# A change to a kernel

A Trainium2 kernel in raw Bass. Each change is traced through the code before it is run; then its result is given, and at the end why.

## The inputs

The reference program's inputs, by name, type and shape:

~~~text
L0_attn_embeddings: float32 [8, 512, 128]
L0_attn_Wq: float32 [16, 128, 8]
L0_attn_bq: float32 [16, 8]
L0_attn_Wk: float32 [16, 128, 8]
L0_attn_bk: float32 [16, 8]
L0_attn_Wv: float32 [16, 128, 8]
L0_attn_bv: float32 [16, 8]
L0_attn_Wo: float32 [128, 128]
L0_attn_bo: float32 [128]
L0_ffn_gate_w: float32 [8, 128]
L0_ffn_gate_b: float32 [8]
L0_ffn_w1: float32 [8, 128, 176]
L0_ffn_b1: float32 [8, 176]
L0_ffn_w3: float32 [8, 128, 176]
L0_ffn_b3: float32 [8, 176]
L0_ffn_w2: float32 [8, 176, 128]
L0_ffn_b2: float32 [8, 128]
L0_ffn_sw1: float32 [128, 176]
L0_ffn_sb1: float32 [176]
L0_ffn_sw3: float32 [128, 176]
L0_ffn_sb3: float32 [176]
L0_ffn_sw2: float32 [176, 128]
L0_ffn_sb2: float32 [128]
L0_c: float32 [8, 128]
L0_wmod: float32 [128, 768]
L1_attn_W_qkv: float32 [128, 384]
L1_attn_b_qkv: float32 [384]
L1_attn_W_proj: float32 [128, 128]
L1_attn_b_proj: float32 [128]
L1_ffn_W_fc: float32 [512, 128]
L1_ffn_W_proj: float32 [128, 512]
L1_c: float32 [8, 128]
L1_wmod: float32 [128, 768]
~~~

## The kernel

This version passes the check below. Parts that the changes do not touch are left out, as marked.

~~~python
from contextlib import ExitStack
import concourse.bass as bass
from concourse import mybir
F32 = mybir.dt.float32
F32R = mybir.dt.float32r
BF16 = mybir.dt.bfloat16
U32 = mybir.dt.uint32
ALU = mybir.AluOpType
ACT = mybir.ActivationFunctionType
AX = mybir.AxisListType
P = 128
NBATCH, SEQ, D = 8, 512, 128
HEADS, DK = 16, 8
# ... lines 14 to 16 left out
EPS = 1e-5
EXPERTS, HID = 8, 176
ROUTE_STEPS = 14
ALL_EXP = EXPERTS + 1
SHARED = -(-HID // P)
ROUTED = EXPERTS * HID // P
HTILES = SHARED + ROUTED
HPAD = HTILES * P
HID_END = HID - P
RW_AT = 64
# ... lines 27 to 33 stand in the diff
CH_SA, CH_CA, CH_GA, CH_SB, CH_CB, CH_GB = range(6)
Q_PARTS = (0, 0, 1, 1, 0, 2)
K_PARTS = (0, 1, 0, 1, 2, 0)
ROWS_H = 64
ROWS_M = 62
R_SHIFT = 62
ALIBI_SHIFT = 40.0
DENS = 1
VW = 32
def offsets(*widths):
# ... lines 44 to 52 left out
def experts_of(j):
    cuts = sorted({j * P, (j + 1) * P} | {e * HID for e in range(EXPERTS) if j * P < e * HID < (j + 1) * P})
    return [(a // HID, a - j * P, z - j * P) for a, z in zip(cuts, cuts[1:])]
# ... lines 56 to 61 left out
def semaphores(nc, ctx, phase, names):
    return {n: ctx.enter_context(nc.semaphore(f"{phase}_{n}")) for n in names.split()}
# ... lines 64 to 67 left out
def setup_phase(nc, dram, sb):
    x, ident = sb["x"], sb["ident"]
    with ExitStack() as ctx:
        def tile(name, shape, dt=F32):
            return ctx.enter_context(nc.sbuf_tensor(name, shape, dt))
        cT = tile("cT", [P, 2, NBATCH])
        half = tile("c_tanh", [P, 2, NBATCH])
# ... lines 75 to 80 left out
        ps = ctx.enter_context(nc.psum_tensor("setup_ps", [P, 3, 512], F32))
        fb = ctx.enter_context(nc.psum_tensor("setup_front", [P, 4, 512], F32))
        s = semaphores(nc, ctx, "su", "c x0 wmod columns load zero ident tanh sil mm mods scaled chain vp bop")
        front = sb["at"][0]
        s["apart"] = sb["apart"]
        block = ctx.enter_context(nc.Block())
        @block.sync
        def _(sp):
# ... lines 89 to 98 left out
            sp.dma_start(sb["rows"][:], dram["rows"].partition_broadcast(P)).then_inc(s["load"], 16)
# ... lines 100 to 103 left out
            sp.wait_ge(s["load"], 16)
        @block.gpsimd
        def _(g):
# ... lines 107 to 117 left out
            g.wait_ge(front["s_read"], 2)
            front_split(g, sb, front, "q", 0)
        @block.scalar
        def _(a):
            a.wait_ge(s["c"], 16)
            nc.scalar.activation(half[:], cT[:], ACT.Tanh, scale=0.5).then_inc(s["tanh"], 1)
# ... lines 124 to 135 left out
        def _(t):
# ... lines 137 to 159 left out
            t.wait_ge(front["s_read"], 1)
# ... lines 161 to 171 left out
        def _(v):
# ... lines 173 to 182 left out
            v.scalar_tensor_tensor(sil2[:], half[:], 1.0, cT[:], ALU.add, ALU.mult).then_inc(s["chain"], 1)
# ... lines 184 to 207 left out
            v.wait_ge(s["load"], 16)
# ... lines 209 to 213 left out
            v.wait_ge(front["s_read"], 3)
            v.wait_ge(front["r"], 1)
            v.tensor_tensor(full[:], full[:], parts["k0"][:], ALU.subtract).then_inc(front["r"], 1)
# ... lines 217 to 221 left out
            v.tensor_tensor(parts["k2"][:], full[:], parts["k1"][:], ALU.subtract).then_inc(front["p2"], 1)
# ... lines 223 to 226 left out
def finish_gather(sp, sb, s, b):
    sp.wait_ge(s["oev"], GROUPS * (b + 1))
    if b > 0:
        sp.wait_ge(s["ctx"], b)
# ... lines 231 to 247 left out
def finish_context(v, sb, s, b):
    v.wait_ge(s["gath"], 16 * (b + 1))
    v.wait_ge(s["dden"], 16 * GROUP * (b + 1))
    v.tensor_tensor(sb["ctxT"][:], sb["ctxN"][:], sb["denB"][:], ALU.mult).then_inc(s["ctx"], 1)
# ... lines 252 to 260 left out
def finish_project(pe, sb, s, b, bank):
    pe.wait_ge(s["ctx"], b + 1)
    pe.wait_ge(s["wog"], 2 * (b + 1))
    for t in range(TILES):
        last = pe.matmul(bank[:, t * P:(t + 1) * P], sb["ctxT"][:, t * P:(t + 1) * P], sb["wog"][:],
                         start=True, stop=True)
    return last
def finish_add(v, sb, s, b, bank):
    xb = sb["x"][:, b * SEQ:(b + 1) * SEQ]
    v.tensor_tensor(xb, xb, bank, ALU.add).then_inc(s["xup"], 1)
# ... lines 271 to 274 left out
        last = v.bn_stats(sb["st"][:, t, :], sb["x"][:, n * SEQ + t * P:n * SEQ + (t + 1) * P])
# ... lines 276 to 279 left out
        last = v.bn_aggr(sb["mv"][:, t, :], sb["st"][:, t, :])
# ... lines 281 to 290 left out
        last = p.tensor_scalar(sb["xn"][:, t, :], sb["x"][:, n * SEQ + t * P:n * SEQ + (t + 1) * P],
                               sb["nmean"][:, t:t + 1], sb["rstd"][:, t:t + 1], ALU.add, ALU.mult)
# ... lines 293 to 296 left out
        last = pe.transpose(out[:, t * P:(t + 1) * P], sb["xn"][:, t, :], sb["ident"][:])
    last.then_inc(s["s_fill"], 1)
def front_project(pe, sb, s, layer, which, out):
    w, hT = sb[f"wqkv{layer}"], sb["hT"]
    if which == "v":
        for t in range(TILES):
            last = pe.matmul(out[:, t * P:(t + 1) * P], hT[:, t * P:(t + 1) * P], w[:, 2 * D:3 * D],
                             start=True, stop=True)
    else:
        last = pe.matmul(out, w[:, 0:D] if which == "q" else w[:, D:2 * D], hT[:], start=True, stop=True)
    last.then_inc(s["s_fill"], 1)
def front_hT(nc, sb, s, layer, n, src):
    nc.scalar.activation(sb["hT"][:], src, ACT.Identity, bias=sb["mods"][:, layer, 0, n:n + 1],
                         scale=sb["mods"][:, layer, 1, n:n + 1]).then_inc(s["s_read"], 1)
def front_qk(nc, sb, s, layer, which, src):
# ... lines 312 to 314 left out
    nc.scalar.activation(sb["full"][which][:], src, ACT.Identity, bias=bias).then_inc(s["s_read"], 1)
def front_v(nc, sb, s, n, src):
    nc.scalar.activation(sb["VP"][:, n % 2, :, :, 0::VW // DK], src.rearrange("p (t h d) -> p t h d", t=TILES, h=HEADS),
                         ACT.Copy).then_inc(s["s_read"], 1)
def front_split(p, sb, s, which, n):
    full, parts = sb["full"][which], sb["parts"]
    k = 2 * n + (1 if which == "q" else 2)
    p.tensor_tensor(full[:], full[:], parts[f"{which}0"][:], ALU.subtract).then_inc(s["r"], 1)
# ... lines 323 to 325 left out
    p.tensor_tensor(parts[f"{which}2"][:], full[:], parts[f"{which}1"][:], ALU.subtract).then_inc(s["p2"], 1)
def front_rows(sp, dram, sb, layer, half, sem):
    for r in range(2):
        sp.dma_start(sb["QP"][6 + r::DK, half], dram[f"spareq{layer}"][r]).then_inc(sem, 16)
        sp.dma_start(sb["KP"][6 + r::DK, half], dram[f"sparek{layer}"][r]).then_inc(sem, 16)
def front_stack(sp, sb, s, which, n, read, parts=(0, 1, 2)):
    k = 2 * n + (1 + which)
    for part in parts:
        if part == 0:
            sp.wait_ge(s["s_read"], read)
# ... lines 336 to 343 left out
def lead_scores(pe, sb, s, m, out):
# ... lines 345 to 350 left out
    else:
        pe.wait_ge(s["m_read"], m)
    for c in range(2):
        p0 = ROWS_H * c
        last = pe.matmul(out[:, c, :], sb["QP"][p0:p0 + ROWS_M, 0, 2 * G + a, qt * P:(qt + 1) * P],
                         sb["KP"][p0:p0 + ROWS_M, 0, 2 * G + a, :], start=True, stop=True)
    last.then_inc(s["m_fill"], 1)
def lead_reduce(v, sb, s, m, src):
    G, t = divmod(m, 2 * TILES)
    v.wait_ge(s["m_fill"], m + 1)
    v.tensor_reduce(sb["mx"][:, G % 2, :, t % 2, t // 2], src, AX.X, ALU.max).then_inc(s["m_read"], 1)
def group_shifts(p, sb, s, G, shift):
# ... lines 363 to 367 left out
    p.tensor_tensor(nmx[:, G % 2, 1, :], nm32[:, G % 2, :], nmx[:, G % 2, 0, :], ALU.subtract).then_inc(s["nmx"], 1)
# ... lines 369 to 373 left out
def scaled_values(p, sb, s, n, read):
    p.wait_ge(s["s_read"], read)
    cols = sb["VD"][:, n % 2, :, :, 0::VW // DK]
    p.tensor_tensor(cols, sb["VP"][:, n % 2, 0:TILES - 1, :, 0::VW // DK],
                    sb["decay"][:].unsqueeze(1).unsqueeze(3).to_broadcast([P, TILES - 1, HEADS, DK]),
                    ALU.mult).then_inc(s["vd"], 1)
def attention_phase(nc, dram, sb, layer):
    causal = layer == 0
# ... lines 382 to 384 left out
    with ExitStack() as ctx:
        def tile(name, shape, dt=F32):
            return ctx.enter_context(nc.sbuf_tensor(f"{ph}_{name}", shape, dt))
        if causal:
            E0 = tile("E0", [P, 2, GROUP, SEQ])
            E13 = tile("E13", [P, 2, GROUP, SEQ])
            E2 = tile("E2", [P, 2, 2, SEQ])
            maskq, maskk = sb["maskq"], sb["maskk"]
        else:
            E = tile("E", [P, TILES, GROUP, SEQ])
            VD, factor, decay = sb["VD"], sb["factor"], sb["decay"]
# ... lines 396 to 402 stand in the diff
        mrow = [s[f"rows{g}"] for g in range(GROUPS)]
        block = ctx.enter_context(nc.Block())
        last_b = NBATCH - 1
        ALLG = NBATCH * GROUPS
        BPG = 6 if causal else 8
        LEAD = 11 if causal else LEAD1
        START = -LEAD if causal else 0
        BPB = BPG * GROUPS
        BEATS = BPB * NBATCH
# ... lines 412 to 421 left out
        END = BEATS + OEV_AT - BPG + 1
        NEXT_FILLS = {(6, 16): "eln", (6, 20): "elog", (7, 10): "erw"} if causal else {(6, 20): "sln"}
# ... lines 424 to 428 left out
        def slots_S(beat):
            if not 0 <= beat < BEATS:
# ... lines 431 to 457 left out
        s_slot, m_slot = {}, {}
        for name in (("ln", 0), ("q", 0), ("k", 0), ("v", 0)):
            s_slot[name] = len(s_slot)
        if not causal:
            s_slot[("max", 0)] = len(s_slot)
            for m in range(LEAD):
                m_slot[("max",) + divmod(m, BPG)] = m
        for beat in range(START, END):
            for name in slots_S(beat) + fills(beat):
                s_slot[name] = len(s_slot)
            if m_of(beat) is not None:
                m_slot[("max",) + m_of(beat)] = len(m_slot)
            if out_of(beat) is not None:
                m_slot[("out", out_of(beat))] = len(m_slot)
        def done_S(b):
            G = GROUPS * (b + 1) - 1
            return s_slot[("exp", G, BPG - 1, 1)] + 1
        @block.tensor
        def _(pe):
            def open_S(name):
                n = s_slot[name]
                if n >= 3:
                    pe.wait_ge(s["s_read"], n - 2)
                return Sb[:, n % 3, :]
            def open_M(name):
                n = m_slot[name]
                if n >= 2:
                    pe.wait_ge(s["m_read"], n - 1)
                return Mb[:, 2 * (n % 2):2 * (n % 2) + 2, :]
# ... lines 487 to 489 left out
            def project(which, n):
                out = open_S((which, n))
                pe.wait_ge(s["s_read"], s_slot[("ln", n)] + 1)
# ... lines 493 to 498 left out
            def max_score(G, t):
# ... lines 500 to 517 left out
                elif t < 4:
                    qt = 3 - t // 2
                    for c in range(2):
                        rows = slice(ROWS_H * c, ROWS_H * (c + 1))
# ... lines 522 to 525 left out
                else:
                    qt = 5 - t
                    w = (qt + 1) * P
                    for c in range(2):
                        rows = slice(ROWS_H * c, ROWS_H * (c + 1))
# ... lines 531 to 556 left out
            def weights_of(b, G, kt, i, lo):
                h = GROUP * (G % GROUPS) + i
                if not causal and lo >= (kt + 1) * P:
                    return VD[:, b % 2, kt, h, :]
                return VP[:, b % 2, kt, h, :]
            def values(G, off):
                b = G // GROUPS
                for kt, lo, hi in CHUNKS[off]:
                    pe.wait_ge(s["diag"], UNITS * G + UNIT_OF[kt] + 1)
                    if kt == 0 and lo == 0:
                        if G > 0:
                            pe.wait_ge(s["oev"], G)
                        if G % GROUPS == 0:
                            pe.wait_ge(s["s_read"], s_slot[("v", b)] + 1)
# ... lines 571 to 573 left out
                    spans = [(lo, cut), (cut, hi)] if not causal and lo < cut < hi else [(lo, hi)]
                    for q0, q1 in spans:
                        for i in range(GROUP):
# ... lines 577 to 586 left out
                            last = pe.matmul(Ob[VW * i:VW * (i + 1), 0, q0:q1], weights_of(b, G, kt, i, q0), moving,
                                             start=(kt == 0 and q0 == 0), stop=False, skip_group_check=True)
                    last.then_inc(s["pv"], 1)
            def start_spikes():
                out = open_S(("sln", 0))
                pe.wait_ge(spk["norm"], 1)
# ... lines 593 to 595 left out
            def start_experts(name):
                out = open_S((name, 0))
                if name == "eln":
                    pe.wait_ge(ex["norm"], 1)
                    for t in range(TILES):
                        last = pe.transpose(out[:, t * P:(t + 1) * P], sb["xn"][:, t, :], sb["ident"][:])
                elif name == "elog":
                    pe.wait_ge(s["s_read"], s_slot[("eln", 0)] + 1)
                    for t in range(TILES):
                        last = pe.matmul(out[:, t * EXPERTS:(t + 1) * EXPERTS], sb["hT"][:, t * P:(t + 1) * P],
                                         sb["gate_w"][:], start=True, stop=True)
                else:
                    pe.wait_ge(ex["ch"], ROUTE_STEPS)
# ... lines 609 to 614 left out
            for beat in range(START, END):
# ... lines 616 to 625 left out
                for G, off in zip(*chunks(beat)):
                    values(G, off)
                for name in fills(beat):
                    if name[0] == "max":
                        if not causal:
                            max_T(name[1])
                    elif name[0] == "ln":
                        norm_T(name[1])
                    elif name[0][0] == "e":
                        start_experts(name[0])
                    elif name[0] == "sln":
                        start_spikes()
                    else:
# ... lines 639 to 644 stand in the diff
                n = s_slot[name]
                a.wait_ge(s["s_fill"], n + 1)
                return Sb[:, n % 3, :]
            def read_hT(n):
                src = filled(("ln", n))
                front_hT(nc, sb, s, layer, n, src)
            def read_qk(which, n):
                src = filled((which, n))
                if n > 0:
# ... lines 654 to 660 left out
            def shift_rows(G):
# ... lines 662 to 664 left out
                nc.scalar.activation(nrow[:, G % 2, :], src[0:32, 0:P // 2].bitcast(BF16), ACT.Copy)\
                  .then_inc(s["s_read"], 1)
            def exp(G, t, c):
# ... lines 668 to 678 left out
                nc.scalar.activation(dst, src, ACT.Exp).then_inc(s["s_read"], 1)
            def start_spikes():
                src = filled(("sln", 0))
                nc.scalar.activation(sb["hT"][:], src, ACT.Identity, bias=sb["mods"][:, 1, 2, 0:1],
                                     scale=sb["mods"][:, 1, 3, 0:1]).then_inc(s["s_read"], 1)
            def start_experts(name):
                src = filled((name, 0))
                if name == "eln":
                    nc.scalar.activation(sb["hT"][:], src, ACT.Identity, bias=sb["mods"][:, 0, 2, 0:1],
                                         scale=sb["mods"][:, 0, 3, 0:1]).then_inc(s["s_read"], 1)
                elif name == "elog":
                    nc.scalar.activation(sb["route"]["raw"][:], src[:, 0:TILES * EXPERTS].rearrange("p (t e) -> p t e", t=TILES),
                                         ACT.Copy).then_inc(s["s_read"], 1)
                else:
                    a.wait_ge(ex["zero"], 1)
                    nc.scalar.activation(sb["hs"][RW_AT:RW_AT + ALL_EXP, 0, 1, :], src[0:ALL_EXP, :], ACT.Copy)\
                      .then_inc(s["s_read"], 1)
            def read_O(G):
# ... lines 697 to 701 left out
                nc.scalar.activation(Oev[:, g, :], Ob[:, 0, :], ACT.Copy).then_inc(s["oev"], 1)
            for beat in range(START, END):
# ... lines 704 to 712 left out
                if causal and beat % BPB == 12 and 1 <= beat // BPB <= 3:
                    w, src = ((sb["w_raw"]["w1"], "w1"), (sb["w_raw"]["w3"], "w3"), (sb["w2"], "w2"))[beat // BPB - 1]
                    a.dma_start(w[:], dram[src]).then_inc(sb["experts_loaded"], 16)
                if causal and divmod(beat, BPB) == (4, 12):
                    a.wait_ge(sb["experts_loaded"], 48)
                    nc.scalar.activation(sb["hi"]["w3"][:], sb["w_raw"]["w3"][:], ACT.Copy).then_inc(ex["hi3"], 1)
                if causal and divmod(beat, BPB) == (7, 1):
                    route_exp(nc, a, sb, ex, 0)
                for name in fills(beat):
# ... lines 722 to 730 left out
                    elif name[0] == "sln":
# ... lines 732 to 735 left out
        def _(v):
            def reduce_max(G, t):
                n = m_slot[("max", G, t)]
# ... lines 739 to 741 left out
                src = Mb[:, 2 * (n % 2):2 * (n % 2) + 2, :]
                if not causal:
                    v.tensor_reduce(mx[:, G % 2, :, t % 2, t // 2], src, AX.X, ALU.max).then_inc(s["m_read"], 1)
                elif t < 4:
                    qt = 3 - t // 2
                    v.tensor_reduce(mx[:, G % 2, :, t % 2, qt], src[:, :, 0:(qt + 1) * P], AX.X, ALU.max)\
                     .then_inc(s["m_read"], 1)
                else:
                    qt = 5 - t
                    v.tensor_reduce(mx[:, G % 2, :, :, qt],
                                    src[:, :, 0:2 * (qt + 1) * P].rearrange("p c (a w) -> p c a w", a=2),
                                    AX.X, ALU.max).then_inc(s["m_read"], 1)
            def add_out(b):
                n = m_slot[("out", b)]
                v.wait_ge(s["m_fill"], n + 1)
                finish_add(v, sb, s, b, Mb[:, 2 * (n % 2), :])
                v.wait_ge(s["xup"], b + 1)
                v.sem_inc(s["m_read"], 1)
            for beat in range(START, END):
# ... lines 761 to 771 left out
                        v.wait_ge(sb["x_rest"], 16)
                    front_stats(v, sb, s, n + 2)
                if at == LN_AT - 6 and 2 <= n + 2 <= last_b:
                    front_aggregate(v, sb, s, n + 2)
                if causal and (n, at) == (4, 3):
                    v.wait_ge(sb["experts_loaded"], 48)
                    v.tensor_scalar(sb["hi"]["w1"][:], sb["w_raw"]["w1"][:], 1.0, None, ALU.mult).then_inc(ex["hi1"], 1)
                if causal and (n, at) == (4, 15):
                    v.wait_ge(ex["hi1"], 1)
                    v.tensor_tensor(sb["lo"]["w1"][:], sb["w_raw"]["w1"][:], sb["hi"]["w1"][:].bitcast(F32), ALU.subtract)\
# ... lines 782 to 788 stand in the diff
                    v.wait_ge(s["s_fill"], s_slot[("ln", last_b)] + 1)
                    expert_normalise(v, sb, ex, 0)
                if causal and (n, at) == (6, 23):
                    v.wait_ge(s["s_read"], s_slot[("elog", 0)] + 1)
                    route_shift(v, sb, ex, 0, sb["route"]["raw"][:])
                if causal and (n, at) == (7, 3):
                    route_softmax(v, sb, ex, 0)
                if causal and (n, at) == (7, 5):
                    route_top(v, sb, ex, 0)
                if causal and (n, at) == (7, 7):
                    route_weights(v, sb, ex, 0)
                if not causal and (n, at) == (6, 12):
                    v.wait_ge(s["norm"], NBATCH)
                    spike_stats(v, sb, spk, 0)
                if not causal and (n, at) == (6, 16):
                    v.wait_ge(s["s_fill"], s_slot[("ln", last_b)] + 1)
                    spike_normalise(v, sb, spk, 0)
                if not causal and (n, at) == (7, 2):
                    spike_stats(v, sb, spk, 1)
                if not causal and (n, at) == (7, 6):
                    v.wait_ge(s["s_fill"], s_slot[("sln", 0)] + 1)
                    spike_normalise(v, sb, spk, 1)
                if at == RECIP_AT and 1 <= n <= last_b:
                    finish_recip(v, sb, s, n - 1)
                if not causal and (n, at) == (1, CTX_AT):
                    v.wait_ge(ex["xup"], NBATCH)
# ... lines 815 to 817 left out
        def _(p):
            def normalise(n):
                if n > 0:
                    p.wait_ge(s["s_fill"], s_slot[("ln", n - 1)] + 1)
                front_normalise(p, sb, s, n)
            def split(which, n):
                p.wait_ge(s["s_read"], s_slot[(which, n)] + 1)
                front_split(p, sb, s, which, n)
            def shifts(G):
                p.wait_ge(s["m_read"], m_slot[("max", G, BPG - 1)] + 1)
                if G >= 2:
                    p.wait_ge(s["s_fill"], s_slot[("max", G - 2)] + 1)
                group_shifts(p, sb, s, G, SHIFT)
            def decayed(n):
                scaled_values(p, sb, s, n, s_slot[("v", n)] + 1)
            def diagonal(G, u):
                if not causal:
                    p.wait_ge(s["s_read"], s_slot[("exp", G, 2 * u + 1, 1)] + 1)
# ... lines 836 to 840 left out
                p.wait_ge(s["s_read"], s_slot[("exp", G, 2 * u + 1, 1)] + 1)
# ... lines 842 to 851 left out
            for beat in range(START, END + 2):
# ... lines 853 to 863 left out
                if not causal and beat == 0:
                    xb = sb["x"][:, last_b * SEQ:]
                    p.wait_ge(ex["t1"], NBATCH)
                    p.tensor_tensor(xb, xb, sb["ctxT"][:], ALU.add).then_inc(ex["xup"], 1)
# ... lines 868 to 879 left out
                if not causal and (n, at) in ((6, 13), (7, 3)):
                    spike_powers(p, sb, spk, n - 6)
                if causal and (n, at) == (6, 6):
                    p.memset(sb["hs"][:, :, 1, :], 0.0).then_inc(ex["zero"], 1)
                if causal and (n, at) == (6, 12):
                    expert_powers(p, sb, ex, 0)
                if causal and (n, at) == (6, 18):
                    p.wait_ge(s["s_read"], s_slot[("eln", 0)] + 1)
                    expert_split(p, sb, ex, 0, sb["h_hi0"][:], sb["h_lo0"][:])
# ... lines 889 to 895 left out
        def _(sp):
            def stack(n, which):
                if n >= 2:
                    sp.wait_ge(s["s_fill"], done_S(n - 2))
                front_stack(sp, sb, s, which, n, s_slot[("qk"[which], n)] + 1)
            def send_rows(G):
                sp.wait_ge(s["s_read"], s_slot[("max", G)] + 1)
# ... lines 903 to 908 left out
            for b in range(NBATCH):
# ... lines 910 to 923 left out
                if b == 0 and not causal:
                    for name in ("wfc", "wproj"):
                        sp.dma_start(sb[name][:], dram[name]).then_inc(spk["load"], 16)
# ... lines 927 to 941 left out
            if causal:
                sp.wait_ge(s["s_read"], s_slot[("erw", 0)] + 1)
                sp.dma_start(sb["rw_dram"][0], sb["hs"][RW_AT:RW_AT + EXPERTS, 0, 1, :]).then_inc(ex["rwd"], 16)
# ... lines 945 to 947 left out
        last = v.bn_stats(r["st"][:, t, :], sb["x"][:, bn * SEQ + t * P:bn * SEQ + (t + 1) * P])
# ... lines 949 to 951 left out
        last = v.bn_aggr(r["mv"][:, t, :], r["st"][:, t, :])
# ... lines 953 to 958 left out
def expert_normalise(v, sb, s, bn):
    v.wait_ge(s["rstd"], bn + 1)
    for t in range(TILES):
        last = v.tensor_scalar(sb["xn"][:, t, :], sb["x"][:, bn * SEQ + t * P:bn * SEQ + (t + 1) * P],
                               sb["route"]["mv"][:, t, 0:1], sb["route"]["rstd"][:, t:t + 1], ALU.subtract, ALU.mult)
    last.then_inc(s["norm"], 1)
def expert_split(p, sb, s, bn, h_hi, h_lo):
    p.tensor_scalar(h_hi, sb["hT"][:], 1.0, 0.0, ALU.mult, ALU.add).then_inc(s["hhi"], 1)
    p.wait_ge(s["hhi"], bn + 1)
    p.tensor_tensor(h_lo, sb["hT"][:], h_hi.bitcast(F32), ALU.subtract).then_inc(s["hlo"], 1)
# ... lines 969 to 971 left out
def route_shift(v, sb, s, bn, logits):
# ... lines 973 to 976 left out
    route_step(v, s, bn, 2, v.tensor_tensor(r["lg"][:], logits, each(r["top"][:], EXPERTS), ALU.subtract))
def route_exp(nc, a, sb, s, bn):
    a.wait_ge(s["ch"], ROUTE_STEPS * bn + 2)
    nc.scalar.activation(sb["route"]["ex"][:], sb["route"]["lg"][:], ACT.Exp).then_inc(s["exp"], 1)
def route_softmax(v, sb, s, bn):
    r = sb["route"]
    v.wait_ge(s["exp"], bn + 1)
    route_step(v, s, bn, 3, v.tensor_reduce(r["sm"][:], r["ex"][:], AX.X, ALU.add))
    route_step(v, s, bn, 4, v.reciprocal(r["rs"][:], r["sm"][:]))
    route_step(v, s, bn, 5, v.tensor_tensor(r["sc"][:], r["ex"][:], each(r["rs"][:], EXPERTS), ALU.mult))
# ... lines 987 to 990 left out
        last = v.max(r["m8"][:, t, :], r["bi"][:, t, :])
    route_step(v, s, bn, 7, last)
    for t in range(TILES):
        last = v.max_index(r["i8"][:, t, :], r["m8"][:, t, :], r["bi"][:, t, :])
    route_step(v, s, bn, 8, last)
def route_weights(v, sb, s, bn):
    r = sb["route"]
    def chosen(k):
        return r["i8f"][:, :, k:k + 1].to_broadcast([P, TILES, EXPERTS])
    numbers = both(sb["iota8"][:], TILES)
    route_step(v, s, bn, 9, v.tensor_copy(r["i8f"][:], r["i8"][:]))
    route_step(v, s, bn, 10, v.tensor_tensor(r["k1"][:], numbers, chosen(0), ALU.is_equal))
    route_step(v, s, bn, 11, v.tensor_tensor(r["k2"][:], numbers, chosen(1), ALU.is_equal))
# ... lines 1004 to 1009 stand in the diff
    with ExitStack() as ctx:
        def tile(name, shape, dt=F32):
            return ctx.enter_context(nc.sbuf_tensor(f"ex_{name}", shape, dt))
        hi, lo, w2, hs, rw = sb["hi"], sb["lo"], sb["w2"], sb["hs"], sb["route"]["rw"]
        xn, hT = sb["xn"], sb["hT"]
        h_hi = [sb["h_hi0"], tile("h_hi1", [P, SEQ], F32R)]
        h_lo = [sb["h_lo0"], tile("h_lo1", [P, SEQ], F32R)]
        R = tile("R", [P, RING, SEQ])
        up3 = tile("up3", [P, 2, SEQ])
        z = tile("z", [P, 2, SEQ])
        th = tile("th", [P, 2, SEQ])
        hh = tile("hh", [P, 2, SEQ])
        t1 = tile("t1", [P, SEQ])
# ... lines 1023 to 1029 stand in the diff
        block = ctx.enter_context(nc.Block())
        N = HTILES
        last_b = NBATCH - 1
        def is_int(b, k):
            return isinstance(b, int) and b == k
        LN, LOGITS, RW = range(3)
        def batches(body):
            for b in range(NBATCH):
                body(b, b % 2)
        @block.sync
        def _(sp):
            def send_weights(bn, half):
# ... lines 1042 to 1044 left out
                sp.dma_start(sb["rw_dram"][half], hs[RW_AT:RW_AT + EXPERTS, half, 1, :]).then_inc(s["rwd"], 16)
            def spread_weights(bn, half, tiles):
                sp.wait_ge(s["rwd"], 16 * (bn + 1))
                for j in tiles:
# ... lines 1049 to 1051 left out
                    for e, p0, p1 in experts_of(j):
                        sp.dma_start(R[p0:p1, r % RING, :], sb["rw_dram"][half, e:e + 1, :].partition_broadcast(p1 - p0))\
# ... lines 1054 to 1069 left out
            sp.wait_ge(nx["s_read"], 5)
            group_rows(sp, sb, nx, 0)
        @block.gpsimd
        def _(p):
            def split(bn, half):
                if bn >= 2:
                    p.wait_ge(s["up"], N * bn - N)
                p.wait_ge(s["hT"], bn + 1)
                expert_split(p, sb, s, bn, h_hi[half][:], h_lo[half][:])
# ... lines 1079 to 1082 left out
            def body(b, half):
                if not is_int(b, last_b):
                    expert_powers(p, sb, s, b + 1)
                    split(b + 1, 1 - half)
# ... lines 1087 to 1093 left out
                if b == 2:
                    p.wait_ge(nx["table"], 32)
                    p.wait_ge(nx["vdz"], 1)
                    for half in range(2):
                        p.tensor_scalar(sb["VD"][:, half, :, :, DENS],
# ... lines 1099 to 1102 left out
                if b == FRONT_AT:
                    for i, which in enumerate("qk"):
                        p.wait_ge(nx["s_read"], 2 + i)
                        front_split(p, front, nx, which, 0)
                if b == last_b:
# ... lines 1108 to 1110 left out
                    p.wait_ge(nx["m_read"], 2 * TILES)
# ... lines 1112 to 1114 left out
        def _(a):
            def read_hT(bn):
                a.wait_ge(s["fill"], 3 * bn + (LN + 1))
                if not is_int(bn, 0):
                    a.wait_ge(s["hlo"], bn)
                nc.scalar.activation(hT[:], Tb[:, 0, :], ACT.Identity, bias=mods[:, 0, 2, bass.ds(bn, 1)],
                                     scale=mods[:, 0, 3, bass.ds(bn, 1)]).then_inc(s["hT"], 1)
                a.wait_ge(s["hT"], bn + 1)
                a.sem_inc(s["free"], 1)
            def read_rw(bn, half):
# ... lines 1125 to 1128 left out
                nc.scalar.activation(hs[RW_AT:RW_AT + ALL_EXP, half, 1, :], Tb[0:ALL_EXP, 0, :], ACT.Copy)\
# ... lines 1130 to 1132 left out
            def up_bias(b, j, n):
                q = (13 * (n % 2) + j) % 2
                a.wait_ge(s["up"], N * b + (j + 1))
                if not (is_int(b, 0) and j < 2):
                    a.wait_ge(s["z"], N * b + (j - 1))
                if j == 1:
                    rows = slice(RW_AT, RW_AT + HID_END)
                    nc.scalar.activation(up3[0:HID_END, q, :], Ab[rows, q, :], ACT.Identity, bias=b3[rows, j:j + 1])\
                      .then_inc(s["u3"], 1)
                    return
                nc.scalar.activation(up3[:, q, :], Bb[:, q, :], ACT.Identity, bias=b3[:, j:j + 1]).then_inc(s["u3"], 1)
# ... lines 1144 to 1157 left out
            def start_next(step):
                src = Fb[:, 0, :]
# ... lines 1160 to 1166 left out
            def shift_rows():
                a.wait_ge(nx["s_fill"], 5)
                nc.scalar.activation(sb["nrow"][:, 0, :], Tb[0:32, 0, 0:P // 2].bitcast(BF16), ACT.Copy)\
                  .then_inc(nx["s_read"], 1)
            def body(b, half):
                for j in range(N):
                    up_bias(b, j, half)
# ... lines 1174 to 1177 left out
                    if not is_int(b, last_b):
# ... lines 1179 to 1182 left out
                        if j == 11:
                            read_rw(b + 1, 1 - half)
                    silu(b, j, half)
            a.sem_inc(s["hT"], 1)
# ... lines 1187 to 1189 left out
        def _(v):
            def logits_of(bn):
                v.wait_ge(s["fill"], 3 * bn + (LOGITS + 1))
                return Tb[:, 0, 0:TILES * EXPERTS].rearrange("p (t e) -> p t e", t=TILES)
            def product(b, j, n):
# ... lines 1195 to 1199 left out
                v.scalar_tensor_tensor(z[0:rows, q, :], Ab[0:rows, q, :], b1[0:rows, j:j + 1], up3[0:rows, q, :],
# ... lines 1201 to 1209 left out
            def gated(b, t1):
# ... lines 1211 to 1213 left out
                v.tensor_tensor(t1[:].rearrange("p (t d) -> p t d", t=TILES),
                                Yb[:, 0, :].rearrange("p (t d) -> p t d", t=TILES),
                                gate[:, bass.ds(b, 1), :].to_broadcast([P, TILES, P]), ALU.mult).then_inc(s["t1"], 1)
            def body(b, half):
                for j in range(N):
                    product(b, j, half)
# ... lines 1220 to 1225 left out
                    if is_int(b, 0) and j == 7:
                        v.wait_ge(s["proj"], 1)
                        finish_add(v, sb, at, last_b, Fb[:, 0, :])
# ... lines 1229 to 1233 left out
                    if not is_int(b, last_b):
# ... lines 1235 to 1238 left out
                        if j == 2:
                            v.wait_ge(s["hT"], b + 1)
# ... lines 1241 to 1251 left out
                    if lead in LEAD_AT:
                        lead_reduce(v, sb, nx, LEAD_AT.index(lead), Fb[:])
                    if j >= SHARED:
                        hidden(b, j, half)
# ... lines 1256 to 1258 left out
        def _(pe):
            def norm_T(bn):
# ... lines 1261 to 1263 left out
                for t in range(TILES):
                    last = pe.transpose(Tb[:, 0, t * P:(t + 1) * P], xn[:, t, :], ident[:])
                last.then_inc(s["fill"], 1)
            def logits(bn):
                pe.wait_ge(s["free"], 3 * bn + LOGITS)
                pe.wait_ge(s["hT"], bn + 1)
                for t in range(TILES):
                    last = pe.matmul(Tb[:, 0, t * EXPERTS:(t + 1) * EXPERTS], hT[:, t * P:(t + 1) * P], gate_w[:],
                                     start=True, stop=True)
                last.then_inc(s["fill"], 1)
            def rw_T(bn):
                pe.wait_ge(s["free"], 3 * bn + RW)
                pe.wait_ge(s["ch"], ROUTE_STEPS * (bn + 1))
                for t in range(TILES):
                    last = pe.transpose(Tb[0:ALL_EXP, 0, t * P:(t + 1) * P], rw[:, t, :], ident[:])
                last.then_inc(s["fill"], 1)
            def up(b, j, half):
                q = (13 * half + j) % 2
                if j == 0:
# ... lines 1283 to 1294 stand in the diff
                    if j == 0 and not is_int(b, 0):
                        pe.wait_ge(s["t1"], b)
                    if j == 1:
                        pe.wait_ge(s["rwT"], b + 1)
                    hidden = hs[:, half, j, :]
                else:
                    r = ROUTED * b + j - SHARED
                    pe.wait_ge(s["hh"], r + 1)
                    hidden = hh[:, r % 2, :]
                for t in range(TILES):
                    last = pe.matmul(Yb[:, 0, t * P:(t + 1) * P], hidden[:, t * P:(t + 1) * P], w2[:, j, :],
                                     start=(j == 0 and t == 0), stop=(j == N - 1), skip_group_check=True)
                last.then_inc(s["down"], 1)
                if j == N - 1:
                    pe.wait_ge(s["down"], N * b + N)
# ... lines 1310 to 1316 stand in the diff
                        down(b - 1, N - 2 + j, 1 - half)
                    if is_int(b, 0) and j == 6:
                        finish_project(pe, sb, at, last_b, Fb[:, 0, :]).then_inc(s["proj"], 1)
                    if b == FRONT_AT and j in (1, 3, 5, 7):
                        step = j // 2
                        if step == 0:
                            pe.wait_ge(at["xup"], NBATCH)
                            front_transpose(pe, front, nx, 0, Fb[:, 0, :])
                        else:
                            pe.wait_ge(nx["s_read"], step)
                            front_project(pe, front, nx, 1, "qkv"[step - 1], Fb[:, 0, :])
                    if (b, j) in LEAD_AT:
                        m = LEAD_AT.index((b, j))
                        if m == 0:
                            pe.wait_ge(nx["s_read"], 4)
                        lead_scores(pe, sb, nx, m, Fb)
                    if b == last_b and j == 8:
                        pe.wait_ge(s["free"], 3 * NBATCH)
                        pe.wait_ge(nx["nmx"], 1)
                        pe.transpose(Tb[0:32, 0, 0:P // 2].bitcast(BF16), sb["nmx"][:, 0].rearrange("p a c -> p (a c)"),
# ... lines 1337 to 1351 left out
        last = v.bn_stats(sb["st"][:, t, :], sb["x"][:, bn * SEQ + t * P:bn * SEQ + (t + 1) * P])
# ... lines 1353 to 1355 left out
        last = v.bn_aggr(sb["mv"][:, t, :], sb["st"][:, t, :])
# ... lines 1357 to 1362 left out
def spike_normalise(v, sb, s, bn):
    v.wait_ge(s["rstd"], bn + 1)
    for t in range(TILES):
        last = v.tensor_scalar(sb["xn"][:, t, :], sb["x"][:, bn * SEQ + t * P:bn * SEQ + (t + 1) * P],
                               sb["mv"][:, t, 0:1], sb["rstd"][:, t:t + 1], ALU.subtract, ALU.mult)
    last.then_inc(s["norm"], 1)
def spike_phase(nc, dram, sb, out):
    x, ident, gate, mods = (sb[n] for n in ("x", "ident", "gateB1", "mods"))
    wfc, wproj, xn = sb["wfc"], sb["wproj"], sb["xn"]
    FT = FFN // P
    last_b = NBATCH - 1
    with ExitStack() as ctx:
        def tile(name, shape, dt=F32):
            return ctx.enter_context(nc.sbuf_tensor(f"sp_{name}", shape, dt))
        hT = [sb["hT"], tile("hT1", [P, SEQ])]
        relu = tile("relu", [P, FT, SEQ])
        sq = tile("sq", [P, 2, FT, SEQ])
        cnt = tile("cnt", [P, 2, SEQ])
# ... lines 1381 to 1387 stand in the diff
        at = sb["attention"]
        block = ctx.enter_context(nc.Block())
        @block.gpsimd
        def _(p):
            def gated(b):
                p.wait_ge(s["lvl"], STEPS * (b + 1))
                if b > 0:
                    p.wait_ge(s["xup"], b)
                end = cut if b == last_b else SEQ
                tiles = end // P
# ... lines 1398 to 1411 left out
        def _(sp):
            finish_gather(sp, sb, at, last_b)
            finish_spread(sp, sb, at, last_b)
            def store(b, lo, hi):
                sp.dma_start(out[b].rearrange("(t p) d -> p t d", p=P)[:, lo // P:hi // P, :],
                             x[:, b * SEQ + lo:b * SEQ + hi].rearrange("p (t d) -> p t d", d=P))\
# ... lines 1418 to 1425 left out
        def _(pe):
            def norm_T(bn):
                if bn >= 2:
                    pe.wait_ge(s["hT"], bn)
                pe.wait_ge(s["norm"], bn + 1)
                for t in range(TILES):
                    last = pe.transpose(Tb[:, 0, t * P:(t + 1) * P], xn[:, t, :], ident[:])
                last.then_inc(s["fill"], 1)
            def up(b, f):
                if f == 0 and b > 0:
                    pe.wait_ge(s["hT"], b + 1)
                if b > 0:
                    pe.wait_ge(s["relu"], FT * (b - 1) + f + 1)
                pe.matmul(Ub[:, f, :], wfc[:, f * P:(f + 1) * P], hT[b % 2][:], start=True, stop=True).then_inc(s["up"], 1)
            def down(b, f):
                pe.wait_ge(s["sq"], FT * b + (f + 1))
                if f == 0 and b >= 2:
                    pe.wait_ge(s["lvl"], STEPS * (b - 1))
                for t in range(TILES):
                    last = pe.matmul(Yb[:, b % 2, t * P:(t + 1) * P], sq[:, b % 2, f, t * P:(t + 1) * P], wproj[:, f, :],
                                     start=(f == 0 and t == 0), stop=(f == FT - 1), skip_group_check=True)
                last.then_inc(s["down"], 1)
# ... lines 1448 to 1454 stand in the diff
                        down(b - 1, f)
                if b == 1:
                    finish_project(pe, sb, at, last_b, Pb[:, 0, :]).then_inc(s["proj"], 1)
            for f in range(FT):
                down(last_b, f)
        @block.scalar
        def _(a):
            def read_hT(bn):
                a.wait_ge(s["fill"], bn + 1)
                if bn >= 2:
                    a.wait_ge(s["up"], FT * (bn - 1))
                nc.scalar.activation(hT[bn % 2][:], Tb[:, 0, :], ACT.Identity, bias=mods[:, 1, 2, bn:bn + 1],
                                     scale=mods[:, 1, 3, bn:bn + 1]).then_inc(s["hT"], 1)
            def squared(b, f):
                a.wait_ge(s["relu"], FT * b + f + 1)
                if b >= 2:
                    a.wait_ge(s["down"], FT * (b - 2) + f + 1)
                nc.scalar.activation(sq[:, b % 2, f, :], relu[:, f, :], ACT.Square).then_inc(s["sq"], 1)
            a.sem_inc(s["hT"], 1)
            a.sem_inc(s["fill"], 1)
            for b in range(NBATCH):
                for f in range(FT):
                    a.wait_ge(s["up"], FT * b + (f + 1))
                    if b > 0:
                        a.wait_ge(s["sq"], FT * (b - 1) + f + 1)
                    nc.scalar.activation(relu[:, f, :], Ub[:, f, :], ACT.Relu).then_inc(s["relu"], 1)
# ... lines 1481 to 1484 left out
                squared(b, FT - 1)
        @block.vector
        def _(v):
            def level(b, k):
                out, src = cnt[:, b % 2, :], Yb[:, b % 2, :]
                if k == 0:
                    v.wait_ge(s["down"], FT * b + FT)
# ... lines 1492 to 1497 left out
            for b in range(NBATCH + 1):
# ... lines 1499 to 1507 left out
                if b == 2:
                    v.wait_ge(s["proj"], 1)
                    finish_add(v, sb, at, last_b, Pb[:, 0, :])
# ... lines 1511 to 1521 left out
def build(nc, dram, out):
    with ExitStack() as ctx:
        sb = {}
        def tile(name, shape, dt=F32):
            sb[name] = ctx.enter_context(nc.sbuf_tensor(name, shape, dt))
# ... lines 1527 to 1551 left out
        tile("hT", [P, SEQ])
# ... lines 1553 to 1556 left out
        sb["parts"] = {n: ctx.enter_context(nc.sbuf_tensor(n, [P, SEQ], BF16)) for n in ("q0", "q1", "q2", "k0", "k1", "k2")}
        sb["full"] = {n: ctx.enter_context(nc.sbuf_tensor(f"full_{n}", [P, SEQ], F32)) for n in "qk"}
        sb["at"] = [semaphores(
            nc, ctx, f"at{layer}", "const const2 table veps rstd norm s_fill s_read m_fill m_read stackedq stackedk "
            "rows0 rows1 rows2 rows3 r p1 p2 nm0 nmx diag vd vdz pv oev compact gath rden rdram dden ctx wog brow xup")
# ... lines 1562 to 1565 left out
        sb["keep"] = ctx
# ... lines 1567 to 1569 left out
        tile("rows", [P, ROWS["end"]])
        for layer in range(2):
            for i, n in enumerate("AB"):
                k = 2 * layer + i
                sb[f"gate{n}{layer}"] = sb["gates"][:, :, k * P:(k + 1) * P]
        for whole, parts in (("columns", COLUMNS), ("rows", ROWS)):
            names = list(parts)
            for n, after in zip(names, names[1:]):
                sb[n] = sb[whole][:, parts[n]:parts[after]]
        for n in ("x1", "x_rest", "gates_late", "gates_sent", "gates_ready", "stored", "apart"):
# ... lines 1580 to 1585 stand in the diff
            sb["ex"] = semaphores(nc, expert_ctx, "ex", "loaded zero hi1 lo1 hi3 stats veps rstd norm fill free hT hhi "
                                  "hlo proj ch exp rwT rwd up u3 z th hh down y t1 xup")
            sb["experts_loaded"] = sb["ex"]["loaded"]
            sb["spread"] = semaphores(nc, expert_ctx, "ex_spread", " ".join(str(c) for c in range(RING)))
            sb["rw_dram"] = nc.dram_tensor("rw_dram", (2, EXPERTS, SEQ), F32, kind="Internal").ap()
            for n in ("hi", "lo"):
                sb[n] = {w: expert_tile(f"{w}_{n}", [P, HPAD], F32R) for w in ("w1", "w3")}
            sb["w2"] = expert_tile("w2", [P, HTILES, D])
            sb["hs"] = expert_tile("hs", [P, 2, SHARED, SEQ])
            for n in ("h_hi0", "h_lo0"):
                sb[n] = expert_tile(n, [P, SEQ], F32R)
            sb["route"] = {n: expert_tile(n, [P, TILES] + shape, dt) for n, shape, dt in (
                ("st", [6], F32), ("mv", [2], F32), ("ve", [], F32), ("rstd", [], F32), ("raw", [EXPERTS], F32),
                ("top", [], F32), ("lg", [EXPERTS], F32), ("ex", [EXPERTS], F32), ("sm", [], F32), ("rs", [], F32),
                ("sc", [EXPERTS], F32), ("bi", [EXPERTS], F32), ("m8", [8], F32), ("i8", [8], U32), ("i8f", [8], F32),
                ("k1", [EXPERTS], F32), ("k2", [EXPERTS], F32), ("k12", [EXPERTS], F32), ("rw", [ALL_EXP], F32))}
            with ExitStack() as raw_ctx:
                sb["w_raw"] = {n: raw_ctx.enter_context(nc.sbuf_tensor(f"{n}_raw", [P, HPAD], F32)) for n in ("w1", "w3")}
                attention_phase(nc, dram, sb, 0)
            for name, shape in (("factor", [P, HEADS, P]), ("decay", [P, HEADS]),
                                ("VD", [P, 2, TILES - 1, HEADS, VW])):
                sb[name] = ctx.enter_context(nc.sbuf_tensor(name, shape, F32, side="right"))
            expert_phase(nc, dram, sb)
        tile("wfc", [P, FFN])
        tile("wproj", [P, FFN // P, P])
# ... lines 1611 to 1637 left out
def constants(np):
# ... lines 1639 to 1659 left out
    half = np.arange(ROWS_H)[:, None]
    mq = np.where(p[None] // 2 == half, np.where(p[None] % 2, 2.0 ** -40, 1.0), 0.0)
    mk = np.where(p[None] // 2 > half, -2.0 ** 100, np.where(p[None] == 2 * half + 1, -2.0 ** 34, 0.0))
# ... lines 1663 to 1666 left out
def layout(np, i):
# ... lines 1668 to 1692 left out
    for n in ("1", "3"):
        up = np.asarray(i[f"L0_ffn_w{n}"]).transpose(1, 0, 2).reshape(D, EXPERTS * HID)
        shared, sb = np.zeros((D, SHARED * P), np.float32), np.zeros(SHARED * P, np.float32)
# ... lines 1696 to 1701 left out
        d[f"w{n}"] = f(np.concatenate([shared, up], 1))
# ... lines 1703 to 1713 left out
    d["wfc"] = f(np.asarray(i["L1_ffn_W_fc"]).T)
    d["wproj"] = f(np.asarray(i["L1_ffn_W_proj"]).T.reshape(FFN // P, P, D).transpose(1, 0, 2))
# ... lines 1716 to 1728 left out
~~~

## The check

Each version is built for the chip and then run in the instruction-level simulator with its race detector on. The run must end, and the outputs must be finite and agree with the reference within bounds. A version can fail by a data race, a semaphore race, a deadlock, NaN or inf, wrong values, a read of memory that it has not written, or a refusal by the build. The simulator fills memory that was never written with NaN and refuses most reads of bytes that still belong to an earlier tile.

## Change 1, to the kernel above

~~~diff
--- before.py
+++ after.py
@@ -27,7 +27,7 @@
 RING = 6
 FRONT_AT = 4
 LEAD1 = 14
-LEAD_AT = [(5, 4), (5, 9), (5, 11), (6, 1), (6, 3), (6, 9), (6, 11), (7, 0), (7, 2), (7, 5), (7, 7), (7, 9), (7, 10), (7, 11)]
+LEAD_AT = [(5, 4), (5, 6), (5, 9), (5, 11), (6, 1), (6, 3), (6, 6), (6, 9), (6, 11), (7, 0), (7, 2), (7, 5), (7, 7), (7, 9)]
 FFN = 512
 STEPS, BETA = 5, 0.9
 GATE_MIN = 0.25
@@ -396,7 +396,7 @@
         mx, nm32, nmx, nrow = (sb[n] for n in ("mx", "nm32", "nmx", "nrow"))
         def bank(name, n=1):
             return ctx.enter_context(nc.psum_tensor(f"{ph}_{name}", [P, n, 512], F32))
-        Mb, Sb, Ob = bank("Mb", 4), bank("Sb", 3), bank("Ob")
+        Mb, Sb, Ob = sb["quad"], bank("Sb", 3), bank("Ob")
         s = sb["attention"] = sb["at"][layer]
         ex, spk = sb["ex"], sb["sp"]
         pk = [s["stackedq"], s["stackedk"]]
@@ -639,6 +639,20 @@
                         project(*name)
                 if not causal and out_of(beat) is not None:
                     out_proj(out_of(beat))
+                if causal and beat in (BEATS, BEATS + 1):
+                    j = beat - BEATS
+                    pe.wait_ge(s["m_read"], len(m_slot))
+                    pe.wait_ge(ex["hlo"], 1)
+                    pe.wait_ge(sb["experts_loaded"], 48)
+                    pe.wait_ge(ex["lo1"], 2)
+                    expert_up(pe, sb, 0, j, sb["h_hi0"][:], sb["h_lo0"][:], (Mb[:, j, :], Mb[:, 2 + j, :]))
+                if not causal and BEATS <= beat < BEATS + FFN // P:
+                    f = beat - BEATS
+                    pe.wait_ge(s["m_read"], len(m_slot))
+                    pe.wait_ge(s["s_read"], s_slot[("sln", 0)] + 1)
+                    pe.wait_ge(spk["load"], 32)
+                    pe.matmul(Mb[:, f, :], sb["wfc"][:, f * P:(f + 1) * P], sb["hT"][:], start=True, stop=True)\
+                      .then_inc(spk["up"], 1)
         @block.scalar
         def _(a):
             def filled(name):
@@ -782,7 +796,8 @@
                      .then_inc(ex["lo1"], 1)
                 if causal and (n, at) == (5, 3):
                     v.wait_ge(ex["hi3"], 1)
-                    v.tensor_tensor(sb["lo"]["w3"][:], sb["w_raw"]["w3"][:], sb["hi"]["w3"][:].bitcast(F32), ALU.subtract)
+                    v.tensor_tensor(sb["lo"]["w3"][:], sb["w_raw"]["w3"][:], sb["hi"]["w3"][:].bitcast(F32), ALU.subtract)\
+                     .then_inc(ex["lo1"], 1)
                 if causal and (n, at) == (6, 10):
                     expert_stats(v, sb, ex, 0)
                 if causal and (n, at) == (6, 14):
@@ -1004,6 +1019,14 @@
     route_step(v, s, bn, 12, v.tensor_tensor(r["k12"][:], r["k1"][:], r["k2"][:], ALU.add))
     route_step(v, s, bn, 13, v.memset(r["rw"][:, :, EXPERTS:ALL_EXP], 1.0))
     route_step(v, s, bn, 14, v.tensor_tensor(r["rw"][:, :, 0:EXPERTS], r["sc"][:], r["k12"][:], ALU.mult))
+def expert_up(pe, sb, b, j, h_hi, h_lo, out):
+    cols = slice(j * P, (j + 1) * P)
+    hi, lo = sb["hi"], sb["lo"]
+    for bank, w in zip(out, ("w1", "w3")[0:1 if j == 1 else 2]):
+        pe.matmul(bank, hi[w][:, cols], h_hi, start=True, stop=False)
+        pe.matmul(bank, hi[w][:, cols], h_lo, start=False, stop=False)
+        last = pe.matmul(bank, lo[w][:, cols], h_hi, start=False, stop=True)
+    last.then_inc(sb["ex"]["up"], 1)
 def expert_phase(nc, dram, sb):
     x, ident, gate, mods = sb["x"], sb["ident"], sb["gateB0"], sb["mods"]
     gate_w, b1, b3 = (sb[n] for n in ("gate_w", "b1", "b3"))
@@ -1023,7 +1046,8 @@
         front = {**sb, "xn": sb["denB"][:].rearrange("p (t d) -> p t d", t=TILES), "hT": sb["ctxN"]}
         def bank(name, n=1):
             return ctx.enter_context(nc.psum_tensor(f"ex_{name}", [P, n, 512], F32))
-        Ab, Bb, Fb, Yb, Tb = bank("Ab", 2), bank("Bb", 2), bank("Fb", 2), bank("Yb"), bank("Tb")
+        Ab, Bb = sb["quad"][:, 0:2, :], sb["quad"][:, 2:4, :]
+        Fb, Yb, Tb = bank("Fb", 2), bank("Yb"), bank("Tb")
         s = sb["ex"]
         at = sb["attention"]
         nx = sb["at"][1]
@@ -1283,12 +1307,7 @@
                     pe.wait_ge(s["hlo"], b + 1)
                 if not (is_int(b, 0) and j < 2):
                     pe.wait_ge(s["z"], N * b + (j - 1))
-                cols = slice(j * P, (j + 1) * P)
-                for bankk, w in ((Ab, "w1"), (Bb, "w3"))[0:1 if j == 1 else 2]:
-                    pe.matmul(bankk[:, q, :], hi[w][:, cols], h_hi[half][:], start=True, stop=False)
-                    pe.matmul(bankk[:, q, :], hi[w][:, cols], h_lo[half][:], start=False, stop=False)
-                    last = pe.matmul(bankk[:, q, :], lo[w][:, cols], h_hi[half][:], start=False, stop=True)
-                last.then_inc(s["up"], 1)
+                expert_up(pe, sb, b, j, h_hi[half][:], h_lo[half][:], (Ab[:, q, :], Bb[:, q, :]))
             def down(b, j, half):
                 if j < SHARED:
                     pe.wait_ge(s["th"], N * b + (j + 1))
@@ -1310,7 +1329,8 @@
                     pe.sem_inc(s["y"], 1)
             def body(b, half):
                 for j in range(N):
-                    up(b, j, half)
+                    if b > 0 or j >= 2:
+                        up(b, j, half)
                     if j >= 2:
                         down(b, j - 2, half)
                     elif not is_int(b, 0):
@@ -1381,7 +1401,7 @@
         t1 = tile("t1", [P, SEQ])
         def bank(name, n=1):
             return ctx.enter_context(nc.psum_tensor(f"sp_{name}", [P, n, 512], F32))
-        Ub, Yb, Tb, Pb = bank("Ub", FT), bank("Yb", 2), bank("Tb"), bank("Pb")
+        Ub, Yb, Tb, Pb = sb["quad"], bank("Yb", 2), bank("Tb"), bank("Pb")
         levels = spike_levels()
         cut = SEQ // TILES
         s = sb["sp"]
@@ -1448,7 +1468,8 @@
             pe.wait_ge(s["load"], 32)
             for b in range(NBATCH):
                 for f in range(FT):
-                    up(b, f)
+                    if b > 0:
+                        up(b, f)
                     if f == 1 and b < last_b:
                         norm_T(b + 1)
                     if b > 0:
@@ -1580,6 +1601,7 @@
             sb[n] = ctx.enter_context(nc.semaphore(n))
         sb["sp"] = semaphores(nc, ctx, "sp", "load stats veps rstd norm fill hT up relu sq down lvl gate proj t1 t1v xup xupv")
         setup_phase(nc, dram, sb)
+        sb["quad"] = ctx.enter_context(nc.psum_tensor("quad", [P, 4, 512], F32))
         with ExitStack() as expert_ctx:
             def expert_tile(name, shape, dt=F32):
                 return expert_ctx.enter_context(nc.sbuf_tensor(f"ex_{name}", shape, dt))
~~~

### Trace

1. The diff, hunk by hunk:
- `LEAD_AT`: new list of (b, j) places for the 14 `lead_scores` calls into `Fb`.
- attention: `Mb` becomes `sb["quad"]` (4 PSUM banks).
- attention PE loop: causal beats BEATS and BEATS+1 issue `expert_up` into `Mb`. Non-causal beats BEATS to BEATS+3 issue the spike up matmuls.
- DVE: the `lo["w3"]` subtract gains an increment of `lo1`.
- `expert_up` is a new function; it increments `ex["up"]`.
- expert phase: `Ab`, `Bb` become views of quad, `up` calls `expert_up`, and `up(0, 0)` and `up(0, 1)` are skipped.
- spike phase: `Ub` is quad, and `up(0, f)` is skipped.
- build: `quad`, [P, 4, 512] F32, entered after `setup_phase`.

2. `LEAD_AT`. Counted: (5,4) (5,6) (5,9) (5,11) is 4, (6,1) (6,3) (6,6) (6,9) (6,11) makes 9, (7,0) (7,2) (7,5) (7,7) (7,9) makes 14. `LEAD1 = 14`, so `m_slot` for the second attention still begins with 14 filled entries. `open_M` for n = 14 waits `m_read` 13, as before.

3. Can the new spacing lock PE and DVE? `lead_scores` for m > 0 waits `m_read` m. At (5,6) PE needs the reduce of m = 0 from (5,4). How DVE forms `lead` is in omitted lines, but the old list had (7,9), (7,10), (7,11) at distance one. The smallest distance is now two, and `up(5, 6)` is already issued before the wait. At its tightest, the reduce has at least as much room as before. Entry j = 6 meets no other `Fb` user: `finish_project` at j == 6 is for b 0, and the front uses b = 4. First use m = 0 stays at (5,4), behind `nx["s_read"]` 4.

4. The shifts need `p.wait_ge(nx["m_read"], 2 * TILES)`, 8. Index 7 was (7,0) and is now (6,9), so `nmx` is ready no later for PE at (7,8). Index 8, group 1, writes `mx[:, 1]` while `group_shifts` reads `mx[:, 0]`: separate halves. The list holds.

5. PSUM space, in banks. Setup: 3 + 4, closed before quad is entered. Attention: 4 + `Sb` 3 + `Ob` 1 = 8. Expert: 4 + `Fb` 2 + `Yb` 1 + `Tb` 1 = 8. Spike: 4 + `Yb` 2 + `Tb` 1 + `Pb` 1 = 8. Exactly the 8 banks that the Trainium skill's PSUM page gives. `quad` belongs to the outer stack and is entered before `expert_ctx`, so the nesting closes in order. Views such as `Ab[rows, q, :]` index an AP that is already sliced; `open_M` results are used the same way (`out[:, c, :]`).

6. Causal `expert_up`, operands. Beat BEATS, j = 0: the pairs are (Mb[:,0], w1) and (Mb[:,2], w3). Beat BEATS+1, j = 1: the slice `[0:1]` leaves only w1 into Mb[:,1]. In the expert phase b = 0, half = 0, q = j % 2: j = 0 reads Ab[:,0] = quad 0 and Bb[:,0] = quad 2; j = 1 reads Ab[:,1] = quad 1, and `up_bias` returns after Ab for j == 1. The banks agree. Each has its own `start=True`, and a zero region is one bank, so none clears another's group.

7. Are the weights written? `hi["w1"]` at (4,3) increments `hi1`, and the w1 subtract follows `v.wait_ge(ex["hi1"], 1)`, incrementing `lo1` to 1. `hi["w3"]` is ACT's at (4,12); DVE waits `hi3` at (5,3) and its subtract now takes `lo1` to 2. PE's `wait_ge(ex["lo1"], 2)` therefore covers all four tiles, since both increments are needed to reach 2. Without the added increment that wait could never pass. `h_hi0` and `h_lo0` come from Pool at (6,18); `hlo` follows a wait on `hhi`, so `wait_ge(ex["hlo"], 1)` covers both. The three loads give 48 on `experts_loaded`.

8. Does PE overwrite a live Mb bank? `pe.wait_ge(s["m_read"], len(m_slot))` asks for every max and out slot. Each `reduce_max` adds 1, and `add_out` adds 1 after waiting `xup`, so the reading has completed. In the second attention the 14 lead reduces supply the first 14 counts. Could a slot be opened after BEATS? Max slots run ahead by LEAD; the last batch's output goes through `Fb` or `Pb` in the following phase. The bodies of `m_of` and `out_of` are left out; nothing printed puts a slot there.

9. Would this wait hold up something DVE needs? By (7,7) DVE needs `exp` from ACT and `elog` from PE at (6,20), both before BEATS. Pool's split at (6,18) needs `eln` at (6,16). PE issued those fills earlier. No cycle.

10. Does the beat loop reach the new beats? `END = BEATS + OEV_AT - BPG + 1`. The causal hunk needs OEV_AT at least 7 with BPG 6; the other needs at least 11 with BPG 8. OEV_AT is in omitted lines. The last group's O read comes at its start + OEV_AT, after eight beats of exp, the diagonal work on Pool and the value matmuls, so a lag of some beats is plausible but not shown. If short, `up` would fall behind and the later phase would hang. It stays open.

11. Skipped `up(0, 0)` and `up(0, 1)`. The removed waits: `hlo` 1 at j == 0, already met by the same PE queue in step 7; `z` was not waited for these. `up(0, 2)` waits `z` 1, from DVE, which follows ACT's `wait_ge(up, 1)`; `up` stands at 2 on entry. Counting continues 3, 4, up to N = 13 for b = 0. Pool's `split(2)` waits `up` 13 before rewriting `h_hi0`, still every reader. `h_hi1` is separate.

12. Spike up in attention 1. `wfc` loads: two DMAs, `spk["load"]` 32, and PE waits 32 before the first matmul. `hT` is written by ACT for `sln`; PE waits its slot + 1 on `s_read`, which ACT alone increments. The last batch's `front_hT` precedes that: `spike_normalise` at (6,16) already waits on ln of last_b, so no later writer of `sb["hT"]` is printed in this phase. f = 0 to 3 write quad banks 0 to 3, the same `Ub[:, f, :]`.

13. Spike phase with `up(0, f)` gone: those had no waits, since both are under b > 0. `spk["up"]` enters at 4; ACT's relu for b = 0 waits 1 to 4. `up(1, f)` waits `hT` 2 and `relu` f + 1, keeping the bank's order. `read_hT(2)` waits `up` 4 before overwriting `hT[0]`, the four matmuls that read it. `norm_T(1)` still waits `norm` 2, from DVE at (7,6).

14. Operand rules: `expert_up` keeps F32R with F32R; the spike matmul keeps F32 with F32; moving width is 512, one bank. Legal as in the moved code. SBUF does not grow.

15. Weighing: no fault is shown in the printed lines. The riskiest new access is the matmul writing Mb at BEATS, closed by `pe.wait_ge(s["m_read"], len(m_slot))`; next is the weight read, closed by `lo1` at 2. What remains is the unseen OEV_AT, which would give a hang if too small. The forecast is a pass.

Verdict before the run: it passes the check (chance of passing: 80 in 100).

### Result

The version passed the check. It also gave the right result on a Trainium2 chip.

## Why change 1 passed

A near version read memory that it had not written, or went out of bounds:

~~~text
RuntimeError: Attempt to read data for psum tensor ex_Bb (id: 7) accessed memory that's potentially conflicting with
  - at0_Mb (line 398, 
~~~

From that version to this one:

~~~diff
--- before.py
+++ after.py
@@ -397,5 +397,5 @@
         def bank(name, n=1):
             return ctx.enter_context(nc.psum_tensor(f"{ph}_{name}", [P, n, 512], F32))
-        Mb, Sb, Ob = bank("Mb", 4), bank("Sb", 3), bank("Ob")
+        Mb, Sb, Ob = sb["quad"], bank("Sb", 3), bank("Ob")
         s = sb["attention"] = sb["at"][layer]
         ex, spk = sb["ex"], sb["sp"]
@@ -1047,5 +1047,6 @@
         def bank(name, n=1):
             return ctx.enter_context(nc.psum_tensor(f"ex_{name}", [P, n, 512], F32))
-        Ab, Bb, Fb, Yb, Tb = bank("Ab", 2), bank("Bb", 2), bank("Fb", 2), bank("Yb"), bank("Tb")
+        Ab, Bb = sb["quad"][:, 0:2, :], sb["quad"][:, 2:4, :]
+        Fb, Yb, Tb = bank("Fb", 2), bank("Yb"), bank("Tb")
         s = sb["ex"]
         at = sb["attention"]
@@ -1401,5 +1402,5 @@
         def bank(name, n=1):
             return ctx.enter_context(nc.psum_tensor(f"sp_{name}", [P, n, 512], F32))
-        Ub, Yb, Tb, Pb = bank("Ub", FT), bank("Yb", 2), bank("Tb"), bank("Pb")
+        Ub, Yb, Tb, Pb = sb["quad"], bank("Yb", 2), bank("Tb"), bank("Pb")
         levels = spike_levels()
         cut = SEQ // TILES
@@ -1601,4 +1602,5 @@
         sb["sp"] = semaphores(nc, ctx, "sp", "load stats veps rstd norm fill hT up relu sq down lvl gate proj t1 t1v xup xupv")
         setup_phase(nc, dram, sb)
+        sb["quad"] = ctx.enter_context(nc.psum_tensor("quad", [P, 4, 512], F32))
         with ExitStack() as expert_ctx:
             def expert_tile(name, shape, dt=F32):
~~~

The new code computes the first up products of one phase inside the phase before it, so results must survive a phase boundary in PSUM. `sb["quad"]` keeps this right: it is entered on the outer stack after `setup_phase`, before attention. Then `Mb`, the pair `Ab`, `Bb`, and `Ub` are names for that one tensor. `expert_up` fills `Mb[:, 0]` and `Mb[:, 2]` for j = 0 and `Mb[:, 1]` for j = 1; `up_bias` and `product` read the same banks as `Ab[:, q]` and `Bb[:, q]`, q = j % 2.

The near version differs only there: each phase opened its own tensors. Its message names `ex_Bb` against `at0_Mb`: the read met bytes still belonging to the attention tensor. The reader is likely the ACT read `Bb[:, q, :]` for j = 0, because `up(0, 0)` was skipped and nothing had written under the name `ex_Bb`. The deciding rule is the checker's: it refuses a read of bytes that still belong to an earlier tensor, and the message names `at0_Mb` as the one in conflict. The near version on a chip: not run.

The overwrite of `Mb` is held by `pe.wait_ge(s["m_read"], len(m_slot))`. The second `.then_inc(ex["lo1"], 1)` lets `wait_ge(ex["lo1"], 2)` pass and cover both `lo` tiles.

The trace in hindsight. The forecast was right. Step 6 decided it, by showing that the early products land in the banks that `Ab` and `Bb` read; step 5 placed `quad` on the outer stack. A detail of step 10: its eight beats of exp hold only for the second layer, since `BPG` is 6 when causal. Step 15 ranks the `m_read` wait as riskiest, while the near run broke on the shared tensor that step 6 passed over as matching banks. Step 8 rests on the left-out bodies of `m_of` and `out_of`, step 3 on the left-out forming of `lead`, and step 10 on the unseen `OEV_AT`. The pass settles step 10: the added beats are reached, so `OEV_AT` is at least 7 for the causal layer and at least 11 for the other.

To carry over. When a matmul moves into an earlier phase and its reader stays in the later one, check that both use one tensor whose lifetime spans both phases. Equal banks under two separately opened PSUM tensors are not enough for this checker.
